# A change to a kernel

A Trainium2 kernel in raw Bass. Each change is traced through the code before it is run; then its result is given, and at the end why.

## The inputs

The reference program's inputs, by name, type and shape:

~~~text
x: float32 [16, 112, 256]
ctx_1024: float32 [16, 375, 256]
mask_Bx1xSxS2_ff1: float32 [16, 1, 112, 375]
g_xattn: float32 [2]
g_ffn: float32 [2]
L0_xattn_Wq: float32 [256, 1024]
L0_xattn_Wk: float32 [256, 1024]
L0_xattn_Wv: float32 [256, 1024]
L0_xattn_Wo: float32 [1024, 256]
L0_xattn_bo: float32 [256]
L0_ffn_w_gate: float32 [768, 256]
L0_ffn_w_up: float32 [768, 256]
L0_ffn_w_down: float32 [256, 768]
L1_xattn_wq_w: float32 [256, 256]
L1_xattn_wq_b: float32 [256]
L1_xattn_wk_w: float32 [256, 256]
L1_xattn_wk_b: float32 [256]
L1_xattn_wv_w: float32 [256, 256]
L1_xattn_wv_b: float32 [256]
L1_xattn_wo_w: float32 [256, 256]
L1_xattn_wo_b: float32 [256]
L1_ffn_norm_weight: float32 [256]
L1_ffn_router_w: float32 [8, 256]
L1_ffn_sw1: float32 [256, 1024]
L1_ffn_sb1: float32 [1024]
L1_ffn_sw2: float32 [1024, 256]
L1_ffn_sb2: float32 [256]
L1_ffn_ew1: float32 [8, 256, 1024]
L1_ffn_eb1: float32 [8, 1024]
L1_ffn_ew2: float32 [8, 1024, 256]
L1_ffn_eb2: float32 [8, 256]
~~~

## The kernel

This version passes the check below. Parts that the changes do not touch are left out, as marked.

~~~python
import concourse.bass as bass
from concourse import mybir
from contextlib import ExitStack
F32 = mybir.dt.float32
F16 = mybir.dt.float16
U32 = mybir.dt.uint32
I32 = mybir.dt.int32
I16, U16 = mybir.dt.int16, mybir.dt.uint16
ALU = mybir.AluOpType
ACT = mybir.ActivationFunctionType
AX = mybir.AxisListType
B, S, D, NC = 16, 112, 256, 375
T = B * S
KD = D // 128
NKV, KV = 3, 125
H = 16
DH0, DH1 = 64, 16
# ... lines 18 to 36 left out
NP = H // 2
# ... lines 38 to 53 left out
    def sb(name, shape, dt=F32):
        return ctx.enter_context(nc.sbuf_tensor(name, shape, dt))
# ... lines 56 to 66 left out
def norm_phase(nc, tag, x_res, ident32, xh, xl, n_out=None, rms_w=None, quant=None, weights=((), 0), start=None,
               quantiser=None):
    with ExitStack() as ctx:
        sb, ps, sem = make_allocators(nc, ctx)
# ... lines 71 to 84 left out
        scaled, w_hi, w_lo, rms_in, tanh_done = (sem(f"{tag}_{n}") for n in (
            "scaled", "w_hi", "w_lo", "rms_in", "tanh_done"))
        chain, var_ready, std_ready = sem(f"{tag}_chain"), sem(f"{tag}_var_ready"), sem(f"{tag}_std_ready")
# ... lines 88 to 95 left out
        def _(sp):
# ... lines 97 to 100 left out
            for i, (src, hi, lo) in enumerate(loads):
                wait(sp, w_lo, i - (SB - 1))
# ... lines 103 to 105 left out
        def _(dve):
            link = Chain(dve, chain)
            def statistics(src, epsilon, ms):
# ... lines 109 to 122 left out
                nc.vector.tensor_copy(tmp[:], var[:]).then_inc(var_ready, 1)
                dve.wait_ge(std_ready, 2 if ms else 1)
# ... lines 125 to 155 left out
            for j in range(NG * KD):
                g, k = j // KD, j % KD
                dve.wait_ge(hi_done, j + 1)
                nc.vector.tensor_tensor(xl[:, k, g * GW:(g + 1) * GW], tp[:, j % 4, 0:GW],
                                        xh[:, k, g * GW:(g + 1) * GW], ALU.subtract).then_inc(lo_done, 1)
# ... lines 161 to 163 left out
        def _(pool):
            for i, (src, hi, lo) in enumerate(loads):
                pool.wait_ge(w_hi, i + 1)
                nc.gpsimd.tensor_tensor(lo, stage[:, i % SB, 0:hi.free_size()], hi, ALU.subtract).then_inc(w_lo, 1)
# ... lines 168 to 174 left out
        def _(act):
            def split(i):
# ... lines 177 to 181 left out
                nc.scalar.activation(hi, st, ACT.Copy).then_inc(w_hi, 1)
            for i in range(min(2, len(loads))):
                split(i)
            for n in range(norms):
                act.wait_ge(var_ready, n + 1)
                nc.scalar.activation(std[:], var[:], ACT.Sqrt).then_inc(std_ready, 1)
# ... lines 188 to 192 left out
            if start is not None:
                _, g_in, gates, tanh_g = start
                act.wait_ge(g_in, 32)
                nc.scalar.activation(tanh_g[:], gates[:], ACT.Tanh).then_inc(tanh_done, 1)
            for j in range(NG * KD):
                g, k = j // KD, j % KD
                act.wait_ge(transposed, j + 1)
                nc.scalar.activation(xh[:, k, g * GW:(g + 1) * GW], tp[:, j % 4, 0:GW],
# ... lines 201 to 204 left out
        def _(pe):
            for j in range(NG * KD):
# ... lines 207 to 210 left out
                for i in range(TG):
                    last = nc.tensor.transpose(tp[:, j % 4, i * S:(i + 1) * S],
                                               xn[:, g * TG + i, k * 128:(k + 1) * 128], ident32[0:S, 0:S])
# ... lines 214 to 218 left out
def products(nc, out, pairs):
    n = len(pairs)
    for i, (wh, wl, mh, ml) in enumerate(pairs):
        nc.tensor.matmul(out, wh, mh, start=(i == 0), stop=False)
# ... lines 223 to 229 stand in the diff
        sb, ps, sem = make_allocators(nc, ctx)
        wq, wk, wv = (sb(f"a0_{n}", [128, 2, KD, IN0], F16) for n in ("wq", "wk", "wv"))
        wo = sb("a0_wo", [128, 2, CK0, D], F16)
        loads = [(A[n][k * 128:(k + 1) * 128, :].rearrange("p (a b) -> p a b", a=1), w[:, 0, k, :], w[:, 1, k, :])
                 for n, w in (("L0_xattn_Wk", wk), ("L0_xattn_Wq", wq), ("L0_xattn_Wv", wv)) for k in range(KD)]
        loads += [(A["L0_xattn_Wo"].rearrange("(k p) n -> p k n", p=128)[:, 4 * k:4 * k + 4, :],
# ... lines 236 to 246 left out
        cx = sb("a0_cx", [128, 2, 2, KD, NC], F16)
        kh, kl = sb("a0_kh", [128, 2, NP, NC], F16), sb("a0_kl", [128, 2, NP, NC], F16)
        qh, ql = sb("a0_qh", [128, 2, NP, 128], F16), sb("a0_ql", [128, 2, NP, 128], F16)
        vh, vl = sb("a0_vh", [KV, NKV, IN0], F16), sb("a0_vl", [KV, NKV, IN0], F16)
        p32 = sb("a0_p32", [S, 2, 2, PW])
        pt = sb("a0_pt", [KV, 2, 2, 2, NKV, 128], F16)
# ... lines 253 to 255 left out
        on = sb("a0_on", [S, IN0])
        oth, otl = sb("a0_oth", [128, CK0, S], F16), sb("a0_otl", [128, CK0, S], F16)
        nw, nws = sb("a0_nw", [128, KD]), sb("a0_nws", [128, KD])
        piece, pair = sb("a0_piece", [128, 3, CH]), sb("a0_pair", [128, 4, 2 * CH], F16)
        ps_s = ps("a0_ps_s", [128, 2, 512])
        ps_t = ps("a0_ps_t", [128, 2, 512])
        ps_o = ps("a0_ps_o", [128, 2, 512])
        ps_j = ps("a0_ps_j", [128, 2, 512])
# ... lines 264 to 275 stand in the diff
        piece_in = [sem(f"a0_piece_in{i}") for i in range(3)]
        pair_kept = [sem(f"a0_pair_kept{i}") for i in range(4)]
        FIRST = [("K0", 0), ("K1", 0), ("K2", 0), ("K3", 0), ("X0", 0), ("X1", 0), ("K4", 0), ("K5", 0), ("Q0", 0),
                 ("Q1", 0), ("K6", 0), ("K7", 0)]
        JOBS_0 = [[("V00", 0)], [("V01", 0), ("V02", 0)], [("V10", 0), ("V11", 0)], [("V12", 0), ("K0", 1)],
                  [("K1", 1), ("Q0", 1)], [("K2", 1), ("K3", 1)], [("OT0", 0), ("Q1", 1), ("K4", 1)],
                  [("K5", 1), ("K6", 1)]]
        ROW_AT = {NP * b + p: TG * n + i for n, b in ((1, 1), (2, 4), (3, 8))
                  for i, (b, p) in enumerate(((b, 2), (b, 3), (b, 6), (b + 1, 2)))}
        X_AT = {NP * b + p: (f"X{k}", n) for n, b in ((1, 2), (2, 5), (3, 9)) for k, p in enumerate((3, 6))}
# ... lines 286 to 301 left out
        NUMBER = {j: i for i, j in enumerate(SEQUENCE)}
        HI_NUMBER = {j: i for i, j in enumerate([j for j in SEQUENCE if j[0] != "W"])}
# ... lines 304 to 325 left out
        def _(sp):
            def load_weight(i):
                src, hi, lo = loads[i]
                wait(sp, w_lo, i - (SB - 1))
# ... lines 330 to 334 left out
            sp.dma_start(ctx32[:], A["ctxT"][:, :, 0:NC].rearrange("k p n -> p k n")).then_inc(ctx_in, 16)
# ... lines 336 to 340 left out
            for i, name in enumerate(("g_xattn", "g_ffn")):
                sp.dma_start(gates[:, 2 * i:2 * i + 2], A[name].partition_broadcast(128)).then_inc(g_in, 16)
            for i in WV:
                load_weight(i)
            sp.dma_start(bo[:], A["L0_xattn_bo"].partition_broadcast(S)).then_inc(bo_in, 16)
            sp.dma_start(nw[:], A["norm_wT"]).then_inc(nw_in, 16)
# ... lines 347 to 349 left out
            def load_piece(i):
                e, at = where(i)
                wait(sp, piece_lo, i - 2)
                sp.dma_start(piece[:, i % 3, :], A["w"][e][:, at:at + CH]).then_inc(piece_in[i % 3], 16)
# ... lines 354 to 364 left out
            for b in range(B):
# ... lines 366 to 370 left out
                sp.dma_start(ctx16[b], cx[:, b % 2, :, :, :].rearrange("p a k n -> p (a k n)")).then_inc(ctx_kept, 16)
# ... lines 372 to 379 left out
            for kept in pair_kept:
                sp.wait_ge(kept, 16 * (PIECES // 4))
        @block.tensor
        def _(pe):
# ... lines 384 to 416 left out
            def job(name, b):
# ... lines 418 to 421 left out
                if (name, b) == ("K0", 0):
                    pe.wait_ge(w_lo, WK[1] + 1)
                if (name, b) == ("Q0", 0):
                    pe.wait_ge(w_lo, WQ[1] + 1)
                    pe.wait_ge(job_lo, NUMBER["X1", 0] + 1)
                if (name, b) == ("V00", 0):
                    pe.wait_ge(w_lo, WV[1] + 1)
                if (name, b) == ("W", 0):
                    pe.wait_ge(w_lo, WO[1] + 1)
                if name == "Q0" and b % TG == 0 and b > 0 and NUMBER["X1", b // TG] + 1 > i - 1:
                    pe.wait_ge(job_lo, NUMBER["X1", b // TG] + 1)
                if name == "X0":
                    pe.wait_ge(normed, TG * (b + 1))
                if (name, b) == ("X0", 0):
                    pe.wait_ge(id_made, 2)
# ... lines 437 to 445 left out
            def scores(g):
# ... lines 447 to 450 left out
                wait(pe, exp_done, 2 * g)
                c = b % 2
                for n, (q, k) in enumerate(((qh, kh), (qh, kl), (ql, kh))):
                    for i in range(2):
# ... lines 455 to 457 left out
                        if n == 2:
                            mm.then_inc(scored, 1)
            def transposes(g):
                for i in range(2):
                    if g == G - 1:
                        pe.wait_ge(exp_done, 2 * g + i + 1)
                    wait(pe, pt_lo, 2 * (g - 1) + i + 1)
# ... lines 465 to 467 left out
                    mm.then_inc(p_transposed, 1)
            def weighted_values(g):
                b, p = divmod(g, NP)
                for i in range(2):
                    h = 2 * p + i
                    pe.wait_ge(pt_lo, 2 * g + i + 1)
# ... lines 474 to 486 left out
            pe.wait_ge(zeroed, 4)
# ... lines 488 to 500 left out
        def _(act):
# ... lines 502 to 520 left out
            def exponentials(g):
                for i in range(2):
                    act.wait_ge(max_ready, 2 * g + i + 1)
                    h = 2 * (g % NP) + i
                    nc.scalar.activation(p32[:, g % 2, i, 0:NC], ps_s[0:S, i, 0:NC], ACT.Exp,
                                         bias=nb[:, g % 2, i:i + 1], scale=SC,
                                         accum_out=rsum[:, h:h + 1]).then_inc(exp_done, 1)
            def transposed_high(g):
                for i in range(2):
                    act.wait_ge(p_transposed, 2 * g + i + 1)
                    wait(act, pv_done, 2 * (g - 2) + i + 1)
                    nc.scalar.activation(pt[:, g % 2, i, 0, :, 0:S], ps_t[0:KV, i, 0:NKV * S].rearrange(
                        "p (t s) -> p t s", t=NKV), ACT.Copy).then_inc(pt_hi, 1)
# ... lines 534 to 538 left out
            def weight_high(i):
                src, hi, lo = loads[i]
                act.wait_ge(w_in[i % SB], 16 * (i // SB + 1))
                nc.scalar.activation(hi, stage[:, i % SB, 0:hi.free_size()], ACT.Copy, scale=WS).then_inc(w_hi, 1)
            def roots(n, t0, t1):
                act.wait_ge(var_ready, n)
                nc.scalar.activation(std[:, t0:t1], var[:, t0:t1], ACT.Sqrt).then_inc(std_ready, 1)
# ... lines 546 to 556 left out
            act.wait_ge(g_in, 32)
            nc.scalar.activation(tanh_g[:], gates[:], ACT.Tanh).then_inc(tanh_done, 1)
            act.wait_ge(zeroed, 4)
# ... lines 560 to 586 left out
        def _(pool):
            for m in (ident32, ident16):
                nc.gpsimd.memset(m[:], 0.0).then_inc(id_zeroed, 1)
            pool.wait_ge(id_zeroed, 2)
# ... lines 591 to 596 stand in the diff
            nc.gpsimd.memset(pt[:].rearrange("p r i a t s -> p (r i a t) s")[:, :, S:], 0.0).then_inc(zeroed, 1)
            def add_bias(b):
                pool.wait_ge(normed, b + 1)
                nc.gpsimd.tensor_tensor(x_res[:, b, :], x_res[:, b, :], bo_g[:], ALU.add).then_inc(bo_added, 1)
# ... lines 601 to 617 left out
        def _(dve):
            link = Chain(dve, chain)
            stat = Chain(dve, stat_chain)
            def low(name, b):
                i = NUMBER[name, b]
                bank, c = i % 2, b % 2
                if name == "W":
                    dve.wait_ge(job_done, i + 1)
                    dve.wait_ge(bo_added, b + 1)
                    nc.vector.scalar_tensor_tensor(out=x_res[:, b, :], in0=ps_j[0:S, bank, 0:D], scalar=gate[:],
                                                   in1=x_res[:, b, :], op0=ALU.mult, op1=ALU.add).then_inc(job_lo, 1)
# ... lines 629 to 650 left out
            def maxima(g):
                for i in range(2):
                    dve.wait_ge(scored, 2 * g + i + 1)
                    wait(dve, max_ready, 2 * (g - 1) + i + 1)
                    nc.vector.tensor_scalar(scaled[:, i, :], ps_s[0:S, i, 0:NC], -SC, None, ALU.mult, ALU.min,
                                            accum_out=nb[:, g % 2, i:i + 1]).then_inc(max_ready, 1)
            def transposed_low(g):
                for i in range(2):
                    dve.wait_ge(pt_hi, 2 * g + i + 1)
                    nc.vector.tensor_tensor(pt[:, g % 2, i, 1, :, 0:S], ps_t[0:KV, i, 0:NKV * S].rearrange(
                        "p (t s) -> p t s", t=NKV), pt[:, g % 2, i, 0, :, 0:S], ALU.subtract).then_inc(pt_lo, 1)
            def normalise(g):
                b, half = g // NP, (g % NP) // 4
                hh = slice(8 * half, 8 * half + 8)
                dve.wait_ge(exp_done, 2 * g + 2)
# ... lines 666 to 676 left out
            def weight_low(i):
                src, hi, lo = loads[i]
                dve.wait_ge(w_hi, i + 1)
                nc.vector.scalar_tensor_tensor(out=lo, in0=stage[:, i % SB, 0:hi.free_size()], scalar=WS, in1=hi,
                                               op0=ALU.mult, op1=ALU.subtract).then_inc(w_lo, 1)
# ... lines 682 to 685 left out
            def variances(t0, t1):
# ... lines 687 to 689 left out
                nc.vector.tensor_scalar(var[:, t0:t1], mv[:, t0:t1, 1], 1e-5, None, ALU.add).then_inc(var_ready, 1)
            def reciprocal_roots(n, t0, t1):
                r, e = rstd[:, t0:t1], near[:, t0:t1]
                dve.wait_ge(std_ready, n)
# ... lines 694 to 698 left out
            def normalise_row(t):
                if t >= TG and t % TG == 0:
                    dve.wait_ge(job_done, NUMBER["X1", t // TG - 1] + 1)
                nc.vector.tensor_scalar(xn[:, t % TG, :], x_res[:, t, :], mv[:, t, 0:1], rstd[:, t:t + 1], ALU.subtract,
                                        ALU.mult).then_inc(normed, 1)
# ... lines 704 to 719 left out
            dve.wait_ge(zeroed, 4)
# ... lines 721 to 727 left out
            dve.wait_ge(tanh_done, 1)
            nc.vector.tensor_scalar(bo_g[:], bo[:], tanh_g[0:S, 0:1], None, ALU.mult).then_inc(bo_scaled, 1)
# ... lines 730 to 757 left out
def feed_forward0_phase(nc, A, x_res, xh, xl, ident32, tanh_g, weights1, stats):
    NP2, W2 = B // 2, 2 * S
    with ExitStack() as ctx:
        sb, ps, sem = make_allocators(nc, ctx)
# ... lines 762 to 789 left out
        def _(sp):
            sp.wait_ge(job_done, 2 * NJ)
            for i, name in enumerate(("wk", "wv", "wq", "wo")):
                sp.dma_start(raw1[i].rearrange("p (k n) -> p k n", k=KD),
                             A[f"L1_xattn_{name}_w"].rearrange("(k p) n -> p k n", p=128)).then_inc(w1_in[i], 16)
# ... lines 795 to 816 left out
        def _(act):
# ... lines 818 to 851 left out
            for i in range(4):
                act.wait_ge(w1_in[i], 16)
                nc.scalar.activation(flat(weights1[i][:, 0]), raw1[i], ACT.Copy, scale=WS).then_inc(w1_hi, 1)
# ... lines 855 to 861 left out
        def _(dve):
# ... lines 863 to 892 left out
            def add_down(g):
                for t in (2 * g, 2 * g + 1):
                    dve.wait_ge(down_done, t + 1)
                    nc.vector.scalar_tensor_tensor(out=x_res[:, t, :], in0=po[0:S, t % 2, 0:D], scalar=gate[:],
                                                   in1=x_res[:, t, :], op0=ALU.mult, op1=ALU.add).then_inc(x_done, 1)
# ... lines 898 to 934 left out
            nc.vector.tensor_scalar(gate[:], sc[0:S, 8:9], tanh_g[0:S, 2:3], KU, ALU.mult, ALU.mult).then_inc(scal, 1)
# ... lines 936 to 954 left out
class WeightQuantiser:
    NAMES = ("L0_ffn_w_up", "L0_ffn_w_gate", "L0_ffn_w_down")
    def __init__(self, nc, A, wup, wgt, wdn, ident32):
        self.nc, self.A, self.out, self.ident32 = nc, A, (wup, wgt, wdn), ident32
# ... lines 959 to 983 left out
        one = self.per_block(a, m)
        return one.unsqueeze(2).to_broadcast([128, one.shape[1], QBLK])
    def load(self, sp):
        for m, name in enumerate(self.NAMES):
            c = self.cols[m]
            sp.dma_start(self.w[:, c].rearrange("p (o d) -> p o d", d=self.A[name].shape[1]),
                         self.A[name].rearrange("(o p) d -> p o d", p=128)).then_inc(self.w_in[m], 16)
# ... lines 991 to 1021 left out
    def transpose(self, pe):
        for n, (m, k, c0, srcs) in enumerate(self.groups):
            pe.wait_ge(self.ready, m + 1)
            wait(pe, self.lo_done, n - 3)
            for i, s in enumerate(srcs):
                mm = self.nc.tensor.transpose(self.tp[:, n % 4, i * 128:(i + 1) * 128], self.q[:, s:s + 128],
                                              self.ident32[:])
            mm.then_inc(self.transposed, 1)
    def high(self, act):
        for n, (m, k, c0, srcs) in enumerate(self.groups):
# ... lines 1032 to 1034 left out
                                      ).then_inc(self.hi_done, 1)
    def low(self, dve):
        for n, (m, k, c0, srcs) in enumerate(self.groups):
            w = 128 * len(srcs)
            dve.wait_ge(self.hi_done, n + 1)
# ... lines 1040 to 1046 stand in the diff
    HG = 8
    HD = HG * DH1
    VW = DH1 + 1
    PW = 384
    with ExitStack() as ctx:
        sb, ps, sem = make_allocators(nc, ctx)
        wk, wv, wq, wo = weights1
        xn = sb("a1_xn", [S, TG, D])
        mv = sb("a1_mv", [S, B, 2])
        var, std, rstd, near = (sb(f"a1_{n}", [S, B]) for n in ("var", "std", "rstd", "near"))
        maskt = sb("a1_mask", [S, 2, NC])
        bias_in = sb("a1_bias_in", [128, 3, KD])
        bias = sb("a1_bias", [128, 3, KD])
# ... lines 1060 to 1067 stand in the diff
        qh, ql = sb("a1_qh", [128, 2, 2, KD, 128], F16), sb("a1_ql", [128, 2, 2, KD, 128], F16)
        vh, vl = sb("a1_vh", [KV, 2, NKV, H, VW], F16), sb("a1_vl", [KV, 2, NKV, H, VW], F16)
        s1, fill = sb("a1_s1", [S, 2, 2, NC]), sb("a1_fill", [S, 2, 2, NC])
        s2 = sb("a1_s2", [S, 2, 2, NC])
        p32 = sb("a1_p32", [S, 2, 2, PW])
        pt = sb("a1_pt", [KV, 2, 2, 2, NKV, 128], F16)
        nb = sb("a1_nb", [S, 2, 2])
        rinv = sb("a1_rinv", [S, H])
        on = sb("a1_on", [S, D])
        pad = sb("a1_pad", [S, 1])
        oth, otl = sb("a1_oth", [128, KD, S], F16), sb("a1_otl", [128, KD, S], F16)
        ps_s = ps("a1_ps_s", [128, 2, 512])
# ... lines 1080 to 1089 stand in the diff
        mask_in = [sem(f"a1_mask_in{i}") for i in range(2)]
        FIRST = [("K0", 0), ("V0", 0), ("X0", 0), ("X1", 0), ("K1", 0), ("Q", 0)]
# ... lines 1092 to 1098 stand in the diff
            if JOBS[p] is None:
                return [(f"X{b % 2}", b // 2 + 1)] if b // 2 + 1 < NG else []
            if (b, p) == (0, 3):
                return [("V1", 0)]
            name, off = JOBS[p]
# ... lines 1104 to 1107 left out
        NUMBER = {j: i for i, j in enumerate(SEQUENCE)}
        HI_NUMBER = {j: i for i, j in enumerate([j for j in SEQUENCE if j[0] != "W"])}
# ... lines 1110 to 1115 left out
        def _(sp):
            def load(b):
                if b >= 2:
                    sp.wait_ge(job_done, NUMBER["V1", b - 2] + 1)
                sp.dma_start(cx[:, b % 2, :, :, :].rearrange("p a k n -> p (a k n)"), ctx16[b]
                             ).then_inc(ctx_in[b % 2], 16)
                wait(sp, masked, NP * (b - 1))
                sp.dma_start(maskt[:, b % 2, :], A["mask"][b]).then_inc(mask_in[b % 2], 16)
            load(0)
            sp.dma_start(bias_in[:], A["L1_qkv_bT"]).then_inc(bias_landed, 16)
            sp.dma_start(bo[:], A["L1_xattn_wo_b"].partition_broadcast(S)).then_inc(small_in, 16)
            def keep(b):
                sp.wait_ge(job_lo, NUMBER["W", b] + 1)
                sp.dma_start(out[b], x_res[:, b, :]).then_inc(kept, 16)
            def load_second(e):
                to = w2s[:] if e == E else w2[:, e]
                sp.dma_start(to.rearrange("p j a n -> p (j a n)"), split_w[e][:, 2 * W1N:2 * WN]).then_inc(w2_in, 16)
# ... lines 1133 to 1141 left out
        def _(pe):
            def job(name, b):
# ... lines 1144 to 1149 left out
                if name == "X0":
                    pe.wait_ge(normed, TG * (b + 1))
# ... lines 1152 to 1186 left out
            def scores(g):
# ... lines 1188 to 1190 left out
                wait(pe, masked, g)
                for n, (q, k) in enumerate(((qh, kh), (qh, kl), (ql, kh))):
                    for i in range(2):
# ... lines 1194 to 1197 left out
                        if n == 2:
                            mm.then_inc(scored, 1)
            def transposes(g):
                wait(pe, pt_lo, g - 1)
                for i in range(2):
                    pe.wait_ge(exp_done, 2 * g + i + 1)
                    for t in range(NKV):
                        mm = nc.tensor.matmul(ps_t[:, 2 * (g % 2) + i, t * S:(t + 1) * S],
                                              p32[:, g % 2, i, t * KV:t * KV + 128], ident32[0:S, 0:S],
                                              start=(t == 0), stop=(t == NKV - 1), is_transpose=True)
                mm.then_inc(p_transposed, 1)
            def take_high(g):
                pe.wait_ge(pt_hi, g + 1)
                for i in range(2):
                    mm = nc.tensor.matmul(ps_t[:, 2 * (g % 2) + i, 0:NKV * S], neg16[0:KV, :],
                                          pt[:, g % 2, 0, i, :, 0:S], start=False, stop=True, skip_group_check=True)
                mm.then_inc(hi_taken, 1)
            def weighted_values(g):
                b, p = divmod(g, NP)
                c = b % 2
                pe.wait_ge(pt_lo, g + 1)
# ... lines 1219 to 1223 left out
                for i, h in enumerate(heads(p)):
                    mm = products(nc, ps_o[:, h * VW:(h + 1) * VW], [
                        (pt[:, g % 2, 0, i, t, :], pt[:, g % 2, 1, i, t, :], vh[:, c, t, h, :], vl[:, c, t, h, :])
                        for t in range(NKV)])
                mm.then_inc(pv_done, 1)
# ... lines 1229 to 1234 stand in the diff
                if 0 <= g - 1 < G:
                    transposes(g - 1)
                for name, b in slot_job(g):
                    job(name, b)
# ... lines 1239 to 1243 left out
        def _(act):
            def high(name, b):
# ... lines 1246 to 1248 left out
                if name[0] == "V":
                    h = int(name[1])
                    nc.scalar.activation(
                        vh[:, c, :, h * HG:(h + 1) * HG, 0:DH1],
# ... lines 1253 to 1258 left out
                elif name == "Q":
                    for par in range(2):
                        for k in range(KD):
                            nc.scalar.activation(q32[:, par, k, :], bank[:, k * S:(k + 1) * S], ACT.Identity,
                                                 bias=bias_q[:, par, k:k + 1], scale=own[:, par:par + 1]
                                                 ).then_inc(q_masked, 1)
                    act.wait_ge(q_masked, 2 * KD * (b + 1))
                    nc.scalar.activation(qh[:, c, :, :, 0:S], q32[:], ACT.Copy).then_inc(job_hi, 1)
                elif name[0] == "X":
                    nc.scalar.activation(xh[:, int(name[1]), b * GW:(b + 1) * GW], bank[:, 0:GW], ACT.Copy
# ... lines 1269 to 1274 left out
            def exponentials(g):
                for i in range(2):
                    act.wait_ge(max_ready, 2 * g + i + 1)
                    nc.scalar.activation(p32[:, g % 2, i, 0:NC], s2[:, g % 2, i, :], ACT.Exp,
                                         bias=nb[:, g % 2, i:i + 1], scale=-1.0).then_inc(exp_done, 1)
            def transposed(g):
                return ps_t[0:KV, 2 * (g % 2):2 * (g % 2) + 2, 0:NKV * S].rearrange("p i (t s) -> p i t s", t=NKV)
            def probabilities_high(g):
                act.wait_ge(p_transposed, g + 1)
                wait(act, pv_done, g - 1)
                nc.scalar.activation(pt[:, g % 2, 0, :, :, 0:S], transposed(g), ACT.Copy).then_inc(pt_hi, 1)
            def probabilities_low(g):
                act.wait_ge(hi_taken, g + 1)
                nc.scalar.activation(pt[:, g % 2, 1, :, :, 0:S], transposed(g), ACT.Copy).then_inc(pt_lo, 1)
            act.wait_ge(var_ready, 1)
            nc.scalar.activation(std[:], var[:], ACT.Sqrt).then_inc(std_ready, 1)
            act.wait_ge(bias_landed, 16)
# ... lines 1292 to 1301 stand in the diff
                if 0 <= g - 1 < G:
                    probabilities_high(g - 1)
                for name, b in slot_job(g):
                    if name != "W":
                        high(name, b)
                if g < G:
                    exponentials(g)
                if 0 <= g - 1 < G:
# ... lines 1310 to 1328 stand in the diff
                nc.gpsimd.tensor_tensor(x_res[:, b, :], x_res[:, b, :], bo_g[:], ALU.add).then_inc(bo_added, 1)
        @block.vector
        def _(dve):
            link = Chain(dve, chain)
# ... lines 1333 to 1335 left out
            def low(name, b):
                i, c = NUMBER[name, b], b % 2
                bank = bank_of(name, b)
                if name == "W":
                    dve.wait_ge(job_done, i + 1)
                    dve.wait_ge(bo_added, b + 1)
                    nc.vector.scalar_tensor_tensor(out=x_res[:, b, :], in0=ps_j[0:S, 0:D], scalar=gate[:],
                                                   in1=x_res[:, b, :], op0=ALU.mult, op1=ALU.add).then_inc(job_lo, 1)
                    return
                dve.wait_ge(job_hi, HI_NUMBER[name, b] + 1)
                if name[0] == "V":
                    hh = slice(int(name[1]) * HG, int(name[1]) * HG + HG)
                    for t in range(NKV):
                        last = nc.vector.tensor_tensor(
                            vl[:, c, t, hh, 0:DH1],
                            bank[0:KV, t * HD:(t + 1) * HD].rearrange("p (h d) -> p h d", h=HG),
                            vh[:, c, t, hh, 0:DH1], ALU.subtract)
# ... lines 1353 to 1368 left out
            def maxima(g):
# ... lines 1370 to 1372 left out
                dve.wait_ge(scored, 2 * g + 2)
                wait(dve, max_ready, 2 * (g - 1))
                r = g % 2
                nc.vector.tensor_tensor(s1[:, r], ps_s[0:S, :, 0:NC],
                                        maskt[:, b % 2:b % 2 + 1, :].to_broadcast([S, 2, NC]), ALU.mult
                                        ).then_inc(masked, 1)
                dve.wait_ge(masked, g + 1)
                link(nc.vector.tensor_scalar(fill[:, r], s1[:, r], 0.0, FILL, ALU.is_equal, ALU.mult))
                wait(dve, exp_done, 2 * (g - 1))
                nc.vector.memset(pad[:], 0.0)
                for i in range(2):
# ... lines 1384 to 1386 left out
                    ).then_inc(max_ready, 1)
            def normalise(b):
                dve.wait_ge(pv_done, NP * (b + 1))
                o = ps_o[0:S, 0:H * VW].rearrange("p (h d) -> p h d", h=H)
                link(nc.vector.reciprocal(rinv[:], o[:, :, DH1]))
                nc.vector.tensor_tensor(on[:].rearrange("p (h d) -> p h d", h=H), o[:, :, 0:DH1],
                                        rinv[:].unsqueeze(2).to_broadcast([S, H, DH1]), ALU.mult).then_inc(o_ready, 1)
            def normalise_row(t):
                nc.vector.tensor_scalar(xn[:, t % TG, :], x_res[:, t, :], mv[:, t, 0:1], rstd[:, t:t + 1], ALU.subtract,
                                        ALU.mult).then_inc(normed, 1)
# ... lines 1397 to 1399 left out
            nc.vector.tensor_scalar(var[:], mv[:, :, 1], 1e-5, None, ALU.add).then_inc(var_ready, 1)
            dve.wait_ge(std_ready, 1)
            link(nc.vector.reciprocal(rstd[:], std[:]))
            link(nc.vector.tensor_tensor(near[:], rstd[:], rstd[:], ALU.mult))
            link(nc.vector.tensor_tensor(near[:], near[:], var[:], ALU.mult))
            link(nc.vector.tensor_scalar(near[:], near[:], -0.5, 1.5, ALU.mult, ALU.add))
# ... lines 1406 to 1414 stand in the diff
            for name, b in FIRST[1:]:
                low(name, b)
            dve.wait_ge(small_in, 16)
            nc.vector.tensor_scalar(bo_g[:], bo[:], tanh_g[0:S, 1:2], None, ALU.mult).then_inc(bo_scaled, 1)
            link(nc.vector.tensor_scalar(gate[:], tanh_g[0:S, 1:2], 1.0 / (WS * WS), None, ALU.mult))
            for g in range(SLOTS):
# ... lines 1421 to 1433 left out
                if G <= g < G + 3:
                    for t in range(5 * (g - G), 5 * (g - G) + 5):
                        nc.vector.bn_stats(stats[:, t, :], x_res[:, t, :])
            dve.wait_ge(job_lo, NUMBER["W", B - 1] + 1)
            nc.vector.bn_stats(stats[:, B - 1, :], x_res[:, B - 1, :])
def moe_front_phase(nc, A, x_all, xh, xl, ident32, tanh_g, split_w, w1, w2s, w2_in, tile_expert, tile_b1, pick, share,
                    target, xt32, xt_in, rows, out, kept, y, stored, stats, first_tile):
    LAG, RING = 3, 4
    SHARED = E - 1
    with ExitStack() as ctx:
        sb, ps, sem = make_allocators(nc, ctx)
# ... lines 1445 to 1460 left out
        both = sb("m_both", [S, B, E], F16)
# ... lines 1462 to 1468 left out
        before, ones = sb("m_before", [S, 128], F16), sb("m_ones", [S, 128], F16)
# ... lines 1470 to 1503 left out
        def _(sp):
            sp.dma_start(nw[:], A["norm_wT"]).then_inc(small_in, 16)
            sp.dma_start(rw32[:], A["router_wT"]).then_inc(small_in, 16)
            sp.dma_start(b2_32, A["b2"]).then_inc(small_in, 16)
            sp.dma_start(b1[:], A["b1T"]).then_inc(small_in, 16)
            def store_rows(g):
                if g < NG - 1:
                    sp.wait_ge(normed, TG * (g + 1))
# ... lines 1512 to 1517 left out
            def fetch(g):
                if g == 0:
                    sp.wait_ge(b2_ready, 1)
                    sp.wait_ge(kept, 16 * B)
# ... lines 1522 to 1528 left out
            def load_first(e, done):
                place = SHARED if e == E else e
                for k in range(KD):
                    for part in range(2):
                        sp.dma_start(w1[part][k][:, place, :],
                                     split_w[e][:, (2 * k + part) * FF1:(2 * k + part + 1) * FF1]).then_inc(done, 16)
# ... lines 1535 to 1578 left out
        def _(pe):
            def transpose(g):
                if g < NG - 1:
                    pe.wait_ge(normed, TG * (g + 1))
# ... lines 1583 to 1627 left out
            def up(n):
# ... lines 1629 to 1634 left out
                products(nc, p1[:, n % 2, 0:GW], [
                    (w1[0][k][:, SHARED, jj], w1[1][k][:, SHARED, jj], xh[:, k, g * GW:(g + 1) * GW],
                     xl[:, k, g * GW:(g + 1) * GW]) for k in range(KD)]).then_inc(up_done, 1)
            def second(n):
                g, j = divmod(n, HC1)
                if n == 0:
                    pe.wait_ge(x_lo, NG * KD)
                    pe.wait_ge(w2_in, 16 * (E + 1))
# ... lines 1643 to 1682 left out
        def _(act):
            def high_x(g):
                for k in range(KD):
                    j = g * KD + k
                    act.wait_ge(x_transposed, j + 1)
                    nc.scalar.activation(xh[:, k, g * GW:(g + 1) * GW], p2[:, j % 4, 0:GW], ACT.Copy).then_inc(x_hi, 1)
# ... lines 1689 to 1697 left out
            act.wait_ge(var_ready, 1)
            nc.scalar.activation(small[:, 1, :], small[:, 0, :], ACT.Sqrt).then_inc(std_ready, 1)
            act.wait_ge(var_ready, 2)
            nc.scalar.activation(small[:, 4, :], small[:, 3, :], ACT.Sqrt).then_inc(std_ready, 1)
            act.wait_ge(scale_ready, 1)
            act.wait_ge(kept, 16 * B)
# ... lines 1704 to 1706 left out
            act.wait_ge(small_in, NSMALL)
# ... lines 1708 to 1719 left out
            nc.scalar.activation(prob[:], lg[:], ACT.Exp, scale=-1.0 / WS).then_inc(exp_done, 1)
# ... lines 1721 to 1732 left out
        def _(dve):
            def low_x(g):
                for k in range(KD):
                    j = g * KD + k
                    dve.wait_ge(x_hi, j + 1)
                    nc.vector.tensor_tensor(xl[:, k, g * GW:(g + 1) * GW], p2[:, j % 4, 0:GW],
                                            xh[:, k, g * GW:(g + 1) * GW], ALU.subtract).then_inc(x_lo, 1)
# ... lines 1740 to 1760 left out
            def reciprocal_root(v, root, out_, n):
                dve.wait_ge(std_ready, n)
# ... lines 1763 to 1773 left out
            nc.vector.tensor_scalar(var, mv[:, :, 1], 1e-5, None, ALU.add).then_inc(var_ready, 1)
# ... lines 1775 to 1777 left out
            nc.vector.tensor_scalar(var2, tmp[:, :, 1], 1e-8, None, ALU.add).then_inc(var_ready, 1)
            dve.wait_ge(var_ready, 2)
# ... lines 1780 to 1783 left out
            dve.wait_ge(kept, 16 * B)
            for g in range(NG - 1):
                for t in range(g * TG, g * TG + TG):
                    nc.vector.tensor_scalar(norm[:, t, 0:D], norm[:, t, 0:D], mv[:, t, 0:1], small[:, 6, t:t + 1],
                                            ALU.subtract, ALU.mult).then_inc(normed, 1)
# ... lines 1789 to 1801 left out
            nc.vector.tensor_scalar(gate[:], tanh_g[0:S, 3:4], 1.0 / WS, None, ALU.mult).then_inc(gate_made, 1)
# ... lines 1803 to 1810 left out
            dve.wait_ge(exp_done, 1)
# ... lines 1812 to 1937 left out
        sb, ps, sem = make_allocators(nc, ctx)
# ... lines 1939 to 2084 left out
def moe_phase(nc, A, x_all, xh, xl, ident32, tanh_g, rows, out, kept, split_w, w2, w2s, w2_in, stats, shared):
    with ExitStack() as ctx:
        sb, ps, sem = make_allocators(nc, ctx)
# ... lines 2088 to 2096 left out
        w1 = [[sb(f"w1{part}{k}", [128, E, FF1], F16) for k in range(KD)] for part in ("h", "l")]
        moe_front_phase(nc, A, x_all, xh, xl, ident32, tanh_g, split_w, w1, w2s, w2_in, tile_expert, tile_b1, pick, share,
                        target, xt32, xt_in, rows, out, kept, y, stored, stats, first_tile)
        routed_experts_phase(nc, w1, w2, tile_expert, tile_b1, pick, share, target, xt32, xt_in, rows, out, stored, ident32,
                             first_tile)
def program(nc, A, out):
    with ExitStack() as ctx:
        sb, ps, sem = make_allocators(nc, ctx)
        x_all = sb("x_res", [128, B, D])
# ... lines 2106 to 2123 stand in the diff
def lay_out(inputs, np):
    g = {k: np.ascontiguousarray(v) for k, v in inputs.items()}
    a = {
        "x": g["x"].reshape(T, D),
# ... lines 2128 to 2134 left out
    w2 = np.concatenate([g["L1_ffn_ew2"], g["L1_ffn_sw2"][None]]).reshape(E + 1, HC1, 128, D)
    a["w"] = np.concatenate([w.transpose(0, 2, 1, 3).reshape(E + 1, 128, -1) for w in (w1, w2)], axis=2)
# ... lines 2137 to 2159 left out
~~~

## The check

Each version is built for the chip and then run in the instruction-level simulator with its race detector on. The run must end, and the outputs must be finite and agree with the reference within bounds. A version can fail by a data race, a semaphore race, a deadlock, NaN or inf, wrong values, a read of memory that it has not written, or a refusal by the build. The simulator fills memory that was never written with NaN and refuses most reads of bytes that still belong to an earlier tile.

## Change 1, to the kernel above

~~~diff
--- before.py
+++ after.py
@@ -223,7 +223,7 @@
         nc.tensor.matmul(out, wh, ml, start=False, stop=False)
         last = nc.tensor.matmul(out, wl, mh, start=False, stop=(i == n - 1))
     return last
-def attention0_phase(nc, A, x_res, xh, xl, ident32, ident16, gates, tanh_g, ctx16, split_w):
+def attention0_phase(nc, A, x_res, xh, xl, ident32, ident16, own, neg16, gates, tanh_g, ctx16, split_w):
     SC = float(DH0) ** -0.5 / (WS * WS)
     PW = 384
     with ExitStack() as ctx:
@@ -264,12 +264,12 @@
         names = ("ctx_in", "bo_in", "zeroed", "ctx_hi", "ctx_lo", "scored", "max_ready", "exp_done",
                  "p_transposed", "pt_hi", "pt_lo", "pv_done", "job_done", "job_hi", "job_lo",
                  "o_ready", "chain", "bo_scaled", "bo_added", "ctx_kept", "nw_in", "nws_ready", "piece_hi", "piece_lo",
-                 "g_in", "tanh_done", "w_hi", "w_lo", "id_zeroed", "id_made", "stat_chain", "var_ready", "std_ready",
+                 "g_in", "tanh_done", "w_hi", "w_lo", "id_zeroed", "id_made", "own_made", "stat_chain", "var_ready", "std_ready",
                  "normed")
         (ctx_in, bo_in, zeroed, ctx_hi, ctx_lo, scored, max_ready, exp_done,
          p_transposed, pt_hi, pt_lo, pv_done, job_done, job_hi, job_lo,
          o_ready, chain, bo_scaled, bo_added, ctx_kept, nw_in, nws_ready, piece_hi, piece_lo,
-         g_in, tanh_done, w_hi, w_lo, id_zeroed, id_made, stat_chain, var_ready, std_ready, normed) = (
+         g_in, tanh_done, w_hi, w_lo, id_zeroed, id_made, own_made, stat_chain, var_ready, std_ready, normed) = (
             sem(f"a0_{n}") for n in names)
         w_in = [sem(f"a0_w_in{i}") for i in range(SB)]
         x_in = [sem(f"a0_x_in{i}") for i in range(2)]
@@ -591,6 +591,15 @@
             for m in (ident32, ident16):
                 nc.gpsimd.affine_select(out=m[:], in_=m[:], compare_op=ALU.not_equal, fill=1.0, base=0,
                                         pattern=[[-1, 128]], channel_multiplier=1).then_inc(id_made, 1)
+            nc.gpsimd.memset(own[:, 0:1], 0.0).then_inc(own_made, 1)
+            nc.gpsimd.memset(own[:, 1:2], 1.0).then_inc(own_made, 1)
+            pool.wait_ge(id_made, 2)
+            nc.gpsimd.tensor_scalar(neg16[:], ident16[:], -1.0, 0.0, ALU.mult, ALU.add).then_inc(own_made, 1)
+            pool.wait_ge(own_made, 3)
+            for n, value in enumerate((1.0, 0.0)):
+                for r in range(4):
+                    nc.gpsimd.memset(own[32 * r:32 * r + DH1, n:n + 1], value).then_inc(own_made, 1)
+                pool.wait_ge(own_made, 3 + 4 * (n + 1))
             for buffer in (qh, ql):
                 nc.gpsimd.memset(buffer[:].rearrange("p c h s -> p (c h) s")[:, :, S:], 0.0).then_inc(zeroed, 1)
             nc.gpsimd.memset(p32[:].rearrange("p r i n -> p (r i) n")[:, :, NC:], 0.0).then_inc(zeroed, 1)
@@ -1040,7 +1049,7 @@
             self.nc.vector.scalar_tensor_tensor(out=self.out[m][:, 1, k, c0:c0 + w], in0=self.tp[:, n % 4, 0:w],
                                                 scalar=WS, in1=self.out[m][:, 0, k, c0:c0 + w], op0=ALU.mult,
                                                 op1=ALU.subtract).then_inc(self.lo_done, 1)
-def attention1_phase(nc, A, x_res, xh, xl, ident32, ident16, tanh_g, ctx16, out, kept, split_w, weights1, w2, w2s, w2_in,
+def attention1_phase(nc, A, x_res, xh, xl, ident32, own, neg16, tanh_g, ctx16, out, kept, split_w, weights1, w2, w2s, w2_in,
                      stats):
     SC = float(DH1) ** -0.5 / (WS * WS)
     FILL = -1.0e9 / SC
@@ -1060,8 +1069,6 @@
         bias_q = sb("a1_bias_q", [128, 2, KD])
         bo, bo_g = sb("a1_bo", [S, D]), sb("a1_bo_g", [S, D])
         gate = sb("a1_gate", [S, 1])
-        own = sb("a1_own", [128, 2])
-        neg16 = sb("a1_neg16", [128, 128], F16)
         cx = sb("a1_cx", [128, 2, 2, KD, NC], F16)
         kh, kl = sb("a1_kh", [128, 2, KD, NC], F16), sb("a1_kl", [128, 2, KD, NC], F16)
         q32 = sb("a1_q32", [128, 2, KD, S])
@@ -1080,10 +1087,10 @@
         ps_t = ps("a1_ps_t", [128, 4, 512])
         ps_o = ps("a1_ps_o", [128, 512])
         ps_j = ps("a1_ps_j", [128, 512])
-        names = ("small_in", "zeroed", "own_made", "scored", "masked", "max_ready", "exp_done", "p_transposed",
+        names = ("small_in", "zeroed", "pad_made", "scored", "masked", "max_ready", "exp_done", "p_transposed",
                  "pt_hi", "hi_taken", "pt_lo", "pv_done", "job_done", "q_masked", "job_hi", "job_lo", "o_ready",
                  "chain", "bias_ready", "bo_scaled", "bo_added", "bias_landed", "var_ready", "std_ready", "normed")
-        (small_in, zeroed, own_made, scored, masked, max_ready, exp_done, p_transposed, pt_hi, hi_taken, pt_lo,
+        (small_in, zeroed, pad_made, scored, masked, max_ready, exp_done, p_transposed, pt_hi, hi_taken, pt_lo,
          pv_done, job_done, q_masked, job_hi, job_lo, o_ready, chain, bias_ready, bo_scaled,
          bo_added, bias_landed, var_ready, std_ready, normed) = (sem(f"a1_{n}") for n in names)
         ctx_in = [sem(f"a1_ctx_in{i}") for i in range(2)]
@@ -1092,7 +1099,7 @@
         JOBS = [("K0", 1), ("K1", 1), ("OT", -1), ("W", -1), ("Q", 1), ("V0", 1), ("V1", 1), None]
         G = B * NP
         SLOTS = G + 4
-        CONSTS, V_CONSTS, Q_CONSTS = 7, 2, 4
+        CONSTS, PADS = 2, 4
         OWN_BANK = {("V0", 0): ps_o, ("X0", 0): ps_t[:, 0], ("X1", 0): ps_t[:, 1], ("K1", 0): ps_t[:, 2]}
         def slot_job(g):
             b, p = divmod(g, NP)
@@ -1229,6 +1236,7 @@
             for name, b in FIRST:
                 job(name, b)
             pe.wait_ge(zeroed, CONSTS)
+            pe.wait_ge(pad_made, PADS)
             for g in range(SLOTS):
                 if g < G:
                     scores(g)
@@ -1292,10 +1300,8 @@
             nc.scalar.mul(bias[:], bias_in[:], WS).then_inc(bias_ready, 1)
             act.wait_ge(bias_ready, 1)
             high("K0", 0)
-            act.wait_ge(zeroed, V_CONSTS)
             for name, b in FIRST[1:-1]:
                 high(name, b)
-            act.wait_ge(zeroed, Q_CONSTS)
             act.wait_ge(bias_ready, 3)
             high("Q", 0)
             for g in range(SLOTS):
@@ -1310,19 +1316,8 @@
                     probabilities_low(g - 1)
         @block.gpsimd
         def _(pool):
-            nc.gpsimd.memset(own[:], 0.0).then_inc(own_made, 1)
-            pool.wait_ge(own_made, 1)
-            for r in range(4):
-                nc.gpsimd.memset(own[32 * r:32 * r + DH1, 0:1], 1.0).then_inc(own_made, 1)
-            pool.wait_ge(own_made, 5)
-            nc.gpsimd.tensor_scalar(own[:, 1:2], own[:, 0:1], -1.0, 1.0, ALU.mult, ALU.add).then_inc(own_made, 1)
-            for buffer, value in ((vl, 0.0), (vh, 1.0)):
-                nc.gpsimd.memset(buffer[:].rearrange("p c t h d -> p (c t h) d")[:, :, DH1:], value).then_inc(zeroed, 1)
-            for buffer in (qh, ql):
-                nc.gpsimd.memset(buffer[:].rearrange("p c a k s -> p (c a k) s")[:, :, S:], 0.0).then_inc(zeroed, 1)
             nc.gpsimd.memset(p32[:].rearrange("p r i n -> p (r i) n")[:, :, NC:], 0.0).then_inc(zeroed, 1)
             nc.gpsimd.memset(pt[:].rearrange("p r a i t s -> p (r a i t) s")[:, :, S:], 0.0).then_inc(zeroed, 1)
-            nc.gpsimd.tensor_scalar(neg16[:], ident16[:], -1.0, 0.0, ALU.mult, ALU.add).then_inc(zeroed, 1)
             pool.wait_ge(bo_scaled, 1)
             for b in range(B):
                 pool.wait_ge(normed, b + 1)
@@ -1406,9 +1401,12 @@
             link(nc.vector.tensor_tensor(rstd[:], rstd[:], near[:], ALU.mult))
             for t in range(TG):
                 normalise_row(t)
+            for buffer, value in ((vl, 0.0), (vh, 1.0)):
+                nc.vector.memset(buffer[:].rearrange("p c t h d -> p (c t h) d")[:, :, DH1:], value).then_inc(pad_made, 1)
+            for buffer in (qh, ql):
+                nc.vector.memset(buffer[:].rearrange("p c a k s -> p (c a k) s")[:, :, S:], 0.0).then_inc(pad_made, 1)
             dve.wait_ge(bias_ready, 1)
             low("K0", 0)
-            dve.wait_ge(own_made, 6)
             for par in range(2):
                 nc.vector.tensor_scalar(bias_q[:, par, :], bias[:, 0, :], own[:, par:par + 1], None, ALU.mult
                                         ).then_inc(bias_ready, 1)
@@ -2106,18 +2104,19 @@
         x_res = x_all[0:S]
         ident32, ident16 = sb("ident32", [128, 128]), sb("ident16", [128, 128], F16)
         gates, tanh_g = sb("gates", [128, 4]), sb("tanh_g", [128, 4])
+        own, neg16 = sb("own", [128, 2]), sb("neg16", [128, 128], F16)
         xh, xl = sb("xh", [128, KD, T], F16), sb("xl", [128, KD, T], F16)
         rows = nc.dram_tensor("normed_rows", (T, D), F32, kind="Internal").ap()
         ctx16 = nc.dram_tensor("ctx16", (B, 128, 2 * KD * NC), F16, kind="Internal").ap()
         split_w = nc.dram_tensor("split_weights", (E + 1, 128, 2 * WN), F16, kind="Internal").ap()
         kept, w2_in = sem("kept"), sem("w2_in")
-        attention0_phase(nc, A, x_res, xh, xl, ident32, ident16, gates, tanh_g, ctx16, split_w)
+        attention0_phase(nc, A, x_res, xh, xl, ident32, ident16, own, neg16, gates, tanh_g, ctx16, split_w)
         stats = sb("row_stats", [S, B, 6])
         shared = sb("shared", [128, 4, 2 * KD * D], F16)
         weights1 = [shared[:, i].rearrange("p (a k n) -> p a k n", a=2, k=KD) for i in range(4)]
         feed_forward0_phase(nc, A, x_res, xh, xl, ident32, tanh_g, weights1, stats)
         w2, w2s = sb("w2", [128, E, HC1, 2, D], F16), sb("w2s", [128, HC1, 2, D], F16)
-        attention1_phase(nc, A, x_res, xh, xl, ident32, ident16, tanh_g, ctx16, out, kept, split_w, weights1, w2, w2s, w2_in,
+        attention1_phase(nc, A, x_res, xh, xl, ident32, own, neg16, tanh_g, ctx16, out, kept, split_w, weights1, w2, w2s, w2_in,
                          stats)
         clear_semaphores(nc)
         moe_phase(nc, A, x_all, xh, xl, ident32, tanh_g, rows, out, kept, split_w, w2, w2s, w2_in, stats, shared)
~~~

### Trace

1. The hunks, in order.
- `attention0_phase` gains the parameters `own` and `neg16`.
- Its semaphore list gains `own_made`, at the same place in the string tuple and the target tuple, before `stat_chain`.
- Its Pool block gains two column memsets of `own`, a `tensor_scalar` into `neg16`, eight 16-partition memsets, and waits on `id_made` and `own_made`.
- `attention1_phase` takes `own, neg16` in place of `ident16`.
- Its own `own` and `neg16` allocations go.
- `own_made` becomes `pad_made` there.
- `CONSTS` goes from 7 to 2 and `PADS = 4` replaces `V_CONSTS, Q_CONSTS`.
- PE gains `pe.wait_ge(pad_made, PADS)`.
- ACT loses two `zeroed` waits.
- Pool loses the making of `own`, the vl/vh and qh/ql pads, and `neg16`.
- DVE gains the four pad memsets and loses `dve.wait_ge(own_made, 6)`.
- `program` allocates `own` and `neg16`, and passes them to both attention phases.

2. Does `own` hold the same values? Before: column 0 was zero, then 1 on partitions 32r to 32r+15, and column 1 was `-own0 + 1`. Now `own[:, 0:1]` gets 0.0 and `own[:, 1:2]` gets 1.0. The loop writes value 1.0 at n=0 and 0.0 at n=1 on 0:16, 32:48, 64:80, 96:112. Partition 5 ends as (1, 0) and partition 20 as (0, 1), as before. The start partitions are 0, 32, 64 and 96, the same as the old memsets used. Values agree.

3. Counts of the new `own_made` are next. Two memsets give 2, and the `neg16` instruction gives 3. `pool.wait_ge(own_made, 3)` needs all three. The n=0 trip adds 4, and its wait is 3+4=7. The n=1 trip adds 4, and its wait is 3+8=11. Every threshold equals the whole number issued so far, all on Pool. No wait asks for more than exists.

4. Pool neighbours. The Trainium skill's GPSIMD page warns that consecutive Pool instructions are not a barrier between Q7 cores. `neg16[:]` reads `ident16[:]`, made by `affine_select`. The added `pool.wait_ge(id_made, 2)` stands in front, and both selects increment `id_made`, so both are complete. The slice memsets overwrite bytes of the column memsets, and the wait for 3 stands between. The n=1 memsets touch another column than n=0. The last wait, 11, proves `own` and `neg16` landed before Pool goes on to the pads. All operands are in SBUF, which Pool may use. PE also waits for `id_made` at 2, and a second waiter changes nothing. This place closes.

5. Could the delay block attention 0? Pool waits here only for its own work. `zeroed` in this phase still gets qh, ql, p32 and pt, four in all, and PE, ACT and DVE wait for 4. They start later, without a cycle.

6. Who writes `own` and `neg16` before attention 1 reads them? The first readers are DVE in `bias_q` (`own[:, par:par + 1]`), ACT in `high("Q", 0)` through `scale=own[...]`, and PE in `take_high` (`neg16[0:KV, :]`). The writer is Pool in attention 0, two phases back. Pool itself waited for completion before it could finish that block, and the feed-forward phase lies between. The tensors live in `program`'s context, so no phase allocation takes their bytes. Later phases are not passed them. The removed `own_made` wait at 6 guarded only a local writer that is gone.

7. `zeroed` in attention 1. Pool now increments for p32 and pt: 2, which equals `CONSTS`. `pad_made` gets vl, vh, qh, ql: 4, which equals `PADS`. PE waits for both after the FIRST jobs. DVE issues the memsets after `normalise_row` for the first TG rows and before `low("K0", 0)`. Nothing ahead of them needs a later PE event: `std_ready` comes from ACT after `var_ready`. X0 needs `normed`, issued before the pads. No cycle arises.

8. Do PE reads of pads come after the writes? `scores(0)` reads qh and ql columns after `pad_made` 4. `weighted_values` reads column 16 of vh and vl, also after it. Both of the c halves are covered by `(c t h)` and `(c a k)`. The memset bytes are vh column 16 = 1.0, vl column 16 = 0.0, q columns 112 to 127 = 0, as before. The pads are written once, and later V and Q jobs write only `0:DH1` and `0:S`.

9. The removed ACT waits are the sharpest question. Can ACT write vh while DVE sets its pad? `high("V0", 0)` writes `vh[:, c, :, 0:8, 0:DH1]`, columns 0 to 15 of each 17-wide row; the memset writes `[:, :, DH1:]`, column 16. With 2-byte elements, row h covers bytes 34h to 34h+31 for data and 34h+32 to 34h+33 for the pad. V0 has its own bank, `ps_o`, and no printed wait ties it to the DVE pads, so the two may run at once. They share no byte, though the regions interleave. The Trainium skill's rule that a narrow element replaces its whole word concerns PSUM only; these two engine writes to SBUF land on the intended bytes.

10. Would a detector that boxes strided patterns object? The former thresholds 2 and 4 on ACT fit such caution. Yet the V1 job of batch 0 is placed at slot 3. Its ACT write to heads 8 to 15 strides over t, and its box would include heads 0 to 7 of t=1 and 2. The printed waits of `weighted_values` do not show its early reads of those heads kept apart from that write. The slot order of that call is left out, so this is a hint, not proof. By bytes there is no conflict.

11. For Q, the ACT write of `qh[..., 0:S]` waits for `bias_ready` at 3. Two of those increments come from DVE `tensor_scalar` instructions behind the pads in a strict FIFO engine, and the bytes are disjoint besides. On DVE, `low("V0", 0)` writes vl columns 0 to 15 beside the pad column, disjoint as well.

12. ACT writes to p32 and pt: `exponentials(0)` waits for `max_ready`, from `scored`, from PE behind `zeroed` 2. Ordered. Pool's later loop that adds `bo_g` still waits for `bo_scaled` and `normed`.

13. Space: 8 bytes plus 256 bytes per partition become resident for all phases. Attention 1 is unchanged in sum, and the others grow by about 264 bytes. The totals cannot be formed from the printed lines. The removed `ident16` name has no remaining printed use in attention 1.

14. Weighing: counts, values and lifetimes all agree. The riskiest new access is ACT's V0 write beside the DVE memset of vh's pad, unordered but disjoint, closed by `0:DH1` against `DH1:`; PE's read is closed by `pe.wait_ge(pad_made, PADS)`. The remaining risk is a coarse race check there, then space. The forecast is a pass.

Verdict before the run: it passes the check (chance of passing: 81 in 100).

### Result

The version passed the check. It also gave the right result on a Trainium2 chip.

## Why change 1 passed

A near version failed with a data race:

~~~text
RaceCondition: Serialization hazard (Pool instruction with Q7 core 0 writing SBUF partitions 32-47 then Pool instruction with Q7 core 2 writing SBUF partitions 32-47): the earlier instruction is Pool instruction #16 and engine Pool is only synchronized with Pool instructions through #12 when the current instruction issues; two Q7 cores both reading, or both writing, the same 16 SBUF partitions at the same time can corrupt data and hang the Pool engine (seen on trn2 hardware). Make the Pool engine wait for the earlier instruction's completion before it issues the current one.
Earlier instruction:
[cut]
~~~

From that version to this one:

~~~diff
--- before.py
+++ after.py
@@ -597,7 +597,8 @@
             nc.gpsimd.tensor_scalar(neg16[:], ident16[:], -1.0, 0.0, ALU.mult, ALU.add).then_inc(own_made, 1)
             pool.wait_ge(own_made, 3)
-            for r in range(4):
-                for n, value in enumerate((1.0, 0.0)):
+            for n, value in enumerate((1.0, 0.0)):
+                for r in range(4):
                     nc.gpsimd.memset(own[32 * r:32 * r + DH1, n:n + 1], value).then_inc(own_made, 1)
+                pool.wait_ge(own_made, 3 + 4 * (n + 1))
             for buffer in (qh, ql):
                 nc.gpsimd.memset(buffer[:].rearrange("p c h s -> p (c h) s")[:, :, S:], 0.0).then_inc(zeroed, 1)
~~~

The place most open to failure is Pool's run of partition-sliced memsets into `own`. The deciding rule comes from the message: two Q7 cores both writing the same 16 SBUF partitions need a completion wait between the instructions. Cores count from the operand's start, so `own[32 * r:32 * r + DH1, n:n + 1]` at r=1 has core 0 writing partitions 32-47. A memset that starts at partition 0 has core 2 there, whatever bytes each touches.

There are two crossings. Before the slices, `pool.wait_ge(own_made, 3)` covers the two column memsets and `neg16`. After them, the qh pad memset covers all 128 partitions. `pool.wait_ge(own_made, 3 + 4 * (n + 1))` reaches 11 at n=1, which is all of the increments, so the slices are complete first. Between n=0 and n=1 each slice repeats the same partitions on core 0, so the wait at 7 is not what avoids this crossing.

The near version lacked both of the loop's waits. Its message has core 0, then core 2, writing 32-47, with Pool synchronized only through #12 and the earlier instruction #16. The text is cut; the pair is likely an r=1 slice and the qh pad memset. The loop's reordering alone would not add an ordering. The old code had `pool.wait_ge(own_made, 5)` before its full-width `tensor_scalar`.

The trace in hindsight. Step 4 came nearest: it found the waits at 3 and 11 standing before and after the slices. Its reason was data dependency, "The slice memsets overwrite bytes of the column memsets"; it did not see that the wait at 11 also keeps core 0 and core 2 apart on partitions 32-47, where the qh pad shares no byte with `own`. Step 14 named another access as riskiest, ACT's V0 write beside the DVE pad.

The recounts hold: 3, 7 and 11 for `own_made`, 2 for `zeroed`, 4 for `pad_made`, 264 bytes per partition.

The pass settles step 10's doubt, which rested on left-out slot lines, and step 13's space total, which could not be formed.

To carry over. When Pool memsets on partition slices with a nonzero start are added or reordered, map Q7 cores from each operand's start partition and look for a completion wait before a neighbouring Pool instruction that puts another core on the same 16 partitions, even where no byte is shared.
